# Sort pass: small per-block operands of the Vector engine's build step moved from SBUF to PSUM

A Trainium2 kernel in raw Bass, reviewed for correctness before it was run.

## The reference

~~~python
import numpy as np
import jax
import jax.numpy as jnp
def _softmax(x, axis=-1):
    return jax.nn.softmax(x, axis=axis)
def _gelu(x):
    return jax.nn.gelu(x, approximate=True)
def _silu(x):
    return jax.nn.silu(x)
def _sigmoid(x):
    return jax.nn.sigmoid(x)
def _layernorm(x, axis=-1, eps=1e-05):
    m = jnp.mean(x, axis=axis, keepdims=True)
    v = jnp.var(x, axis=axis, keepdims=True)
    return (x - m) / jnp.sqrt(v + eps)
def _scatter_add(tgt, idx, src, axis=0):
    return tgt.at[idx].add(src)
def _segment_sum(src, seg, n):
    return jax.ops.segment_sum(src, seg, n)
kernel_name = 'mk_gnn_resnorm_d4_gnn_r8_561e7b'
def setup_inputs(seed: int=0):
    np.random.seed(seed)
    _w = jnp.asarray
    def _rec_inputs():
        import jax
        import jax.numpy as jnp
        _gk = jax.random.key(seed)
        x = -0.0009044 + 1 * jax.random.normal(jax.random.fold_in(_gk, 1), (12500, 16), jnp.float32)
        _s = jax.random.randint(jax.random.fold_in(_gk, 2), (200000,), 0, 12500, jnp.int32)
        _d = jax.random.randint(jax.random.fold_in(_gk, 3), (200000,), 0, 12500, jnp.int32)
        _loop = jnp.arange(12500, dtype=jnp.int32)
        src = jnp.concatenate([_s, _d, _loop])
        dst = jnp.concatenate([_d, _s, _loop])
        _o = jnp.argsort(dst, stable=True)
        src = src[_o]
        dst = dst[_o]
        edge_attr_16 = -0.00010739 + 0.99994 * jax.random.normal(jax.random.fold_in(_gk, 12), (412500, 16), jnp.float32)
        edge_type_8 = jax.random.randint(jax.random.fold_in(_gk, 14), (412500,), 0, 8, jnp.int32)
        return (x, src, dst, edge_attr_16, edge_type_8)
    x, src, dst, edge_attr_16, edge_type_8 = _rec_inputs()
    def _L0_gnn_setup():
        import jax, jax.numpy as jnp
        import numpy as np
        N_NODES = 12500
        N_EDGES = 125000
        MSG_DIM = 16
        HID_DIM = 16
        N_EDGE_TYPE = 8
        key = jax.random.key(seed)
        ks = jax.random.split(key, 9)
        features = jax.random.normal(ks[0], (N_NODES, HID_DIM), dtype=jnp.float32)
        edge_src = jax.random.randint(ks[1], (N_EDGES,), 0, N_NODES, dtype=jnp.int32)
        edge_dst = jax.random.randint(ks[2], (N_EDGES,), 0, N_NODES, dtype=jnp.int32)
        edge_type = jax.random.randint(ks[3], (N_EDGES,), 0, N_EDGE_TYPE, dtype=jnp.int32)
        edge_emb = jax.random.normal(ks[4], (N_EDGE_TYPE, MSG_DIM * HID_DIM), dtype=jnp.float32) * 0.1
        s = 1.0 / np.sqrt(HID_DIM)
        w_ih = jax.random.uniform(ks[5], (3 * HID_DIM, MSG_DIM), minval=-s, maxval=s, dtype=jnp.float32)
        w_hh = jax.random.uniform(ks[6], (3 * HID_DIM, HID_DIM), minval=-s, maxval=s, dtype=jnp.float32)
        b_ih = jax.random.uniform(ks[7], (3 * HID_DIM,), minval=-s, maxval=s, dtype=jnp.float32)
        b_hh = jax.random.uniform(ks[8], (3 * HID_DIM,), minval=-s, maxval=s, dtype=jnp.float32)
        return {'features': features, 'edge_src': edge_src, 'edge_dst': edge_dst, 'edge_type': edge_type, 'edge_emb': edge_emb, 'w_ih': w_ih, 'w_hh': w_hh, 'b_ih': b_ih, 'b_hh': b_hh}
    _L0_gnn_all = _L0_gnn_setup()
    _L0_gnn_in = {k: v for k, v in _L0_gnn_all.items() if k in ('edge_emb', 'w_ih', 'w_hh', 'b_ih', 'b_hh')}
    del _L0_gnn_all
    def _L1_gnn_setup():
        import jax, jax.numpy as jnp
        import numpy as np
        IN_FEATS = 16
        OUT_FEATS = 16
        EDGE_FEATS = 16
        N_NODES = 6250
        N_EDGES = 100000
        key = jax.random.key(seed)
        k = jax.random.split(key, 7)
        feat = jax.random.normal(k[0], (N_NODES, IN_FEATS), dtype=jnp.float32)
        efeat = jax.random.normal(k[1], (N_EDGES, EDGE_FEATS), dtype=jnp.float32)
        We = jax.random.normal(k[2], (EDGE_FEATS, IN_FEATS * OUT_FEATS), dtype=jnp.float32) * 0.1
        be = jax.random.normal(k[3], (IN_FEATS * OUT_FEATS,), dtype=jnp.float32) * 0.1
        bias = jax.random.normal(k[4], (OUT_FEATS,), dtype=jnp.float32) * 0.1
        src = jax.random.randint(k[5], (N_EDGES,), 0, N_NODES, dtype=jnp.int64 if jax.config.jax_enable_x64 else jnp.int32)
        dst = jnp.sort(jax.random.randint(k[6], (N_EDGES,), 0, N_NODES, dtype=jnp.int64 if jax.config.jax_enable_x64 else jnp.int32))
        return {'feat': feat, 'efeat': efeat, 'We': We, 'be': be, 'bias': bias, 'src': src, 'dst': dst, 'num_nodes': N_NODES}
    _L1_gnn_all = _L1_gnn_setup()
    _L1_gnn_in = {k: v for k, v in _L1_gnn_all.items() if k in ('We', 'be', 'bias')}
    del _L1_gnn_all
    def _L2_gnn_setup():
        import jax, jax.numpy as jnp
        import numpy as np
        NUM_ENTITIES = 12500
        NUM_RELATIONS = 8
        NUM_CLASSES = 16
        HIDDEN = 16
        NUM_EDGES = 400000
        def rgcn_conv(x, src, dst, edge_type, W, root, bias):
            num_nodes = x.shape[0]
            x_src = x[src]
            msg = jnp.zeros((src.shape[0], W.shape[2]), x.dtype)
            for r in range(NUM_RELATIONS):
                msg = msg + jnp.where((edge_type == r)[:, None], x_src @ W[r], jnp.zeros((), x.dtype))
            cnt = jnp.zeros((num_nodes, NUM_RELATIONS), x.dtype).at[dst, edge_type].add(1.0)
            norm = 1.0 / jnp.maximum(cnt[dst, edge_type], 1.0)
            agg = jax.ops.segment_sum(msg * norm[:, None], dst, num_segments=num_nodes)
            return agg + x @ root + bias
        key = jax.random.key(seed)
        ks = jax.random.split(key, 9)
        s = 1.0 / np.sqrt(HIDDEN)
        edge_index = jax.random.randint(ks[0], (2, NUM_EDGES), 0, NUM_ENTITIES, dtype=jnp.int32)
        edge_type = jax.random.randint(ks[1], (NUM_EDGES,), 0, NUM_RELATIONS, dtype=jnp.int32)
        return {'embed': jax.random.normal(ks[2], (NUM_ENTITIES, HIDDEN), jnp.float32), 'W1': jax.random.normal(ks[3], (NUM_RELATIONS, HIDDEN, HIDDEN), jnp.float32) * s, 'root1': jax.random.normal(ks[4], (HIDDEN, HIDDEN), jnp.float32) * s, 'b1': jnp.zeros((HIDDEN,), jnp.float32), 'W2': jax.random.normal(ks[5], (NUM_RELATIONS, HIDDEN, NUM_CLASSES), jnp.float32) * s, 'root2': jax.random.normal(ks[6], (HIDDEN, NUM_CLASSES), jnp.float32) * s, 'b2': jnp.zeros((NUM_CLASSES,), jnp.float32), 'edge_index': edge_index, 'edge_type': edge_type}
    _L2_gnn_all = _L2_gnn_setup()
    _L2_gnn_in = {k: v for k, v in _L2_gnn_all.items() if k in ('W1', 'root1', 'b1', 'W2', 'root2', 'b2')}
    del _L2_gnn_all
    def _L3_gnn_setup():
        import jax, jax.numpy as jnp
        import numpy as np
        STALK_DIM = 16
        N_NODES = 6250
        N_EDGES = 50000
        HIDDEN = 64
        key = jax.random.key(seed)
        k1, k2, k3, k4 = jax.random.split(key, 4)
        d = STALK_DIM
        x = jax.random.normal(k1, (N_NODES, d), dtype=jnp.float32)
        edge_index = jax.random.randint(k2, (2, N_EDGES), 0, N_NODES, dtype=jnp.int64)
        W1 = jax.random.normal(k3, (HIDDEN, 2 * d), dtype=jnp.float32) * (1.0 / np.sqrt(2 * d))
        b1 = jnp.zeros((HIDDEN,), dtype=jnp.float32)
        W2 = jax.random.normal(k4, (d, HIDDEN), dtype=jnp.float32) * (1.0 / np.sqrt(HIDDEN))
        b2 = jnp.zeros((d,), dtype=jnp.float32)
        return {'x': x, 'edge_index': edge_index, 'W1': W1, 'b1': b1, 'W2': W2, 'b2': b2}
    _L3_gnn_all = _L3_gnn_setup()
    _L3_gnn_in = {k: v for k, v in _L3_gnn_all.items() if k in ('W1', 'b1', 'W2', 'b2')}
    del _L3_gnn_all
    return {'x': x, 'src': src, 'dst': dst, 'edge_attr_16': edge_attr_16, 'edge_type_8': edge_type_8, 'L0_gnn_edge_emb': _L0_gnn_in['edge_emb'], 'L0_gnn_w_ih': _L0_gnn_in['w_ih'], 'L0_gnn_w_hh': _L0_gnn_in['w_hh'], 'L0_gnn_b_ih': _L0_gnn_in['b_ih'], 'L0_gnn_b_hh': _L0_gnn_in['b_hh'], 'L1_gnn_We': _L1_gnn_in['We'], 'L1_gnn_be': _L1_gnn_in['be'], 'L1_gnn_bias': _L1_gnn_in['bias'], 'L2_gnn_W1': _L2_gnn_in['W1'], 'L2_gnn_root1': _L2_gnn_in['root1'], 'L2_gnn_b1': _L2_gnn_in['b1'], 'L2_gnn_W2': _L2_gnn_in['W2'], 'L2_gnn_root2': _L2_gnn_in['root2'], 'L2_gnn_b2': _L2_gnn_in['b2'], 'L3_gnn_W1': _L3_gnn_in['W1'], 'L3_gnn_b1': _L3_gnn_in['b1'], 'L3_gnn_W2': _L3_gnn_in['W2'], 'L3_gnn_b2': _L3_gnn_in['b2']}
def reference(x, src, dst, edge_attr_16, edge_type_8, L0_gnn_edge_emb, L0_gnn_w_ih, L0_gnn_w_hh, L0_gnn_b_ih, L0_gnn_b_hh, L1_gnn_We, L1_gnn_be, L1_gnn_bias, L2_gnn_W1, L2_gnn_root1, L2_gnn_b1, L2_gnn_W2, L2_gnn_root2, L2_gnn_b2, L3_gnn_W1, L3_gnn_b1, L3_gnn_W2, L3_gnn_b2):
    import jax
    import jax.numpy as jnp
    def _L0_gnn_ref(features, edge_src, edge_dst, edge_type, edge_emb, w_ih, w_hh, b_ih, b_hh):
        import jax, jax.numpy as jnp
        import numpy as np
        N_NODES = 12500
        N_EDGES = 125000
        MSG_DIM = 16
        HID_DIM = 16
        N_EDGE_TYPE = 8
        n_nodes = features.shape[0]
        A = edge_emb[edge_type].reshape(-1, MSG_DIM, HID_DIM)
        h_src = features[edge_src]
        msg = jnp.einsum('emh,eh->em', A, h_src)
        m = jax.ops.segment_sum(msg, edge_dst, num_segments=n_nodes)
        gi = m @ w_ih.T + b_ih
        gh = features @ w_hh.T + b_hh
        i_r, i_z, i_n = jnp.split(gi, 3, axis=-1)
        h_r, h_z, h_n = jnp.split(gh, 3, axis=-1)
        r = jax.nn.sigmoid(i_r + h_r)
        z = jax.nn.sigmoid(i_z + h_z)
        n = jnp.tanh(i_n + r * h_n)
        h_new = (1.0 - z) * n + z * features
        return h_new
    def _L1_gnn_ref(feat, efeat, We, be, bias, src, dst, num_nodes):
        import jax, jax.numpy as jnp
        import numpy as np
        IN_FEATS = 16
        OUT_FEATS = 16
        EDGE_FEATS = 16
        N_NODES = 6250
        N_EDGES = 100000
        w = (efeat @ We + be).reshape(-1, IN_FEATS, OUT_FEATS)
        m = jnp.einsum('ei,eio->eo', feat[src], w)
        neigh = jax.ops.segment_sum(m, dst, num_segments=num_nodes)
        return neigh + feat + bias
    def _L2_gnn_ref(embed, W1, root1, b1, W2, root2, b2, edge_index, edge_type):
        import jax, jax.numpy as jnp
        import numpy as np
        NUM_ENTITIES = 12500
        NUM_RELATIONS = 8
        NUM_CLASSES = 16
        HIDDEN = 16
        NUM_EDGES = 400000
        def rgcn_conv(x, src, dst, edge_type, W, root, bias):
            num_nodes = x.shape[0]
            x_src = x[src]
            msg = jnp.zeros((src.shape[0], W.shape[2]), x.dtype)
            for r in range(NUM_RELATIONS):
                msg = msg + jnp.where((edge_type == r)[:, None], x_src @ W[r], jnp.zeros((), x.dtype))
            cnt = jnp.zeros((num_nodes, NUM_RELATIONS), x.dtype).at[dst, edge_type].add(1.0)
            norm = 1.0 / jnp.maximum(cnt[dst, edge_type], 1.0)
            agg = jax.ops.segment_sum(msg * norm[:, None], dst, num_segments=num_nodes)
            return agg + x @ root + bias
        src, dst = (edge_index[0], edge_index[1])
        h = rgcn_conv(embed, src, dst, edge_type, W1, root1, b1)
        h = jax.nn.relu(h)
        h = rgcn_conv(h, src, dst, edge_type, W2, root2, b2)
        return jax.nn.log_softmax(h, axis=1)
    def _L3_gnn_ref(x, edge_index, W1, b1, W2, b2):
        import jax, jax.numpy as jnp
        import numpy as np
        STALK_DIM = 16
        N_NODES = 6250
        N_EDGES = 50000
        HIDDEN = 64
        d = x.shape[1]
        n = x.shape[0]
        src, dst = (edge_index[0], edge_index[1])
        xs, xd = (x[src], x[dst])
        def reflection(a, b):
            h = jax.nn.relu(jnp.concatenate([a, b], axis=1) @ W1.T + b1)
            return h @ W2.T + b2
        def householder(v):
            vn = v / jnp.maximum(jnp.linalg.norm(v, axis=1, keepdims=True), 1e-12)
            return jnp.eye(d, dtype=v.dtype)[None] - 2.0 * vn[:, :, None] * vn[:, None, :]
        F_s = householder(reflection(xs, xd))
        F_d = householder(reflection(xd, xs))
        L_sd = -jnp.einsum('eki,ekj->eij', F_s, F_d)
        ones_e = jnp.ones(src.shape[0], dtype=x.dtype)
        deg = jnp.zeros(n, dtype=x.dtype).at[src].add(ones_e).at[dst].add(ones_e)
        deg_inv_sqrt = 1.0 / jnp.sqrt(jnp.maximum(deg, 1e-05))
        coef = deg_inv_sqrt[src] * deg_inv_sqrt[dst]
        msg_s = coef[:, None] * jnp.einsum('eij,ej->ei', L_sd, xd)
        msg_d = coef[:, None] * jnp.einsum('eji,ej->ei', L_sd, xs)
        out = x - jnp.zeros_like(x).at[src].add(msg_s) - jnp.zeros_like(x).at[dst].add(msg_d)
        return jax.nn.relu(out)
    edge_index = jnp.stack([src, dst])
    x = _layernorm(x + _L0_gnn_ref(x, src, dst, edge_type_8, L0_gnn_edge_emb, L0_gnn_w_ih, L0_gnn_w_hh, L0_gnn_b_ih, L0_gnn_b_hh), axis=-1)
    x = _layernorm(x + _L1_gnn_ref(x, edge_attr_16, L1_gnn_We, L1_gnn_be, L1_gnn_bias, src, dst, 12500), axis=-1)
    x = _layernorm(x + _L2_gnn_ref(x, L2_gnn_W1, L2_gnn_root1, L2_gnn_b1, L2_gnn_W2, L2_gnn_root2, L2_gnn_b2, edge_index, edge_type_8), axis=-1)
    x = _layernorm(x + _L3_gnn_ref(x, edge_index, L3_gnn_W1, L3_gnn_b1, L3_gnn_W2, L3_gnn_b2), axis=-1)
    return x
_drawn_inputs = setup_inputs
def setup_inputs(seed=0):
    import zlib
    import numpy as np
    out = dict(_drawn_inputs(seed))
    spreads = {'L2_gnn_b1': (0.0, 0.1),
     'L2_gnn_b2': (0.0, 0.1),
     'L3_gnn_b1': (0.0, 0.399),
     'L3_gnn_b2': (0.0, 0.34)}
    factors = {'L1_gnn_bias': 3.838}
    for name, (base, spread) in spreads.items():
        noise = np.random.default_rng([zlib.crc32(name.encode()), seed]).standard_normal(out[name].shape)
        drawn = base * np.exp(spread * noise) if base else spread * noise
        out[name] = jnp.asarray(drawn.astype(out[name].dtype))
    for name, factor in factors.items():
        out[name] = (out[name] * factor).astype(out[name].dtype)
    return out
~~~

## The kernel before

This version passed the check below.

Parts that the change does not touch are left out, as marked.

~~~python
from contextlib import ExitStack, contextmanager
import concourse.bass as bass
import concourse.mybir as mybir
import numpy as np
F32, I32, BF16 = mybir.dt.float32, mybir.dt.int32, mybir.dt.bfloat16
F16, F8, I16 = mybir.dt.float16, mybir.dt.float8e4, mybir.dt.int16
ALU = mybir.AluOpType
ACT = mybir.ActivationFunctionType
AX = mybir.AxisListType
P = 128
N_NODES = 12500
N_EDGES = 412500
D = 16
TYPES = 8
BLOCKS = -(-N_NODES // P)
NODE_PAD = BLOCKS * P
JUNK = NODE_PAD - 1
LAST_NODES = N_NODES - (BLOCKS - 1) * P
REAL_TILES = -(-N_EDGES // P)
LOAD_GROUPS = -(-REAL_TILES // P)
TILES = LOAD_GROUPS * P
LAST_FULL = N_EDGES // P - (LOAD_GROUPS - 1) * P
LAST_EDGES = N_EDGES % P
G = 4
Q = 4
QUADS = -(-BLOCKS // Q)
C = 5
SPARE = 3
SECOND = 32
STEPS = 7
CT = STEPS * C
ROUNDS = CT
PER_CHUNK = 1873
ATTR_TILES = TILES
GROUP = 320
GROUPS = N_NODES // GROUP
SELF = GROUPS
NT = GROUPS + 1
BATCH = 10
BATCHES = NT // BATCH
SPREAD = 3
HOTS = GROUPS * SPREAD + 1
SLOTS = QUADS * P * NT
TRASH = SLOTS + TILES * P
RW = D + 5
ST_SEL = HOTS * P
ST_KIND = ST_SEL + NT * P
ST_CODE = ST_KIND + NT * 8
ST_SELT = ST_CODE + NT * 4
ST_BYTES = ST_SELT + NT * P
NOWHERE = 1000000.0
ATTR_SHARE = 18
SORT_SHARE = 15
LOCAL = 127
T_BIG = 4096.0
ONES = 2
XW = D + ONES
AW = D + 1
X3W = 20
HID = 64
EPS = 1e-5
EVEN = "the count is even, and the loop goes by twos"
assert all(n * PER_CHUNK >> 16 == n // CT for n in range(TILES + CT)) and (TILES + CT) * PER_CHUNK < 1 << 24
assert ROUNDS % 2 == 1 and (-(-REAL_TILES // CT) + 1) * CT <= TILES
BOUNDED = "a block's range ends with the last tile, and a chunk of pads may follow"
def memory(nc, ctx):
    m = type("Memory", (), {})()
    m.dma_sem = lambda name: ctx.enter_context(nc.semaphore(name))
    sb = lambda name, shape, dt=F32: ctx.enter_context(nc.sbuf_tensor(name, shape, dt))
    m.src_lo = sb("src_lo", [P, TILES], BF16)
    m.src_hi = sb("src_hi", [P, TILES], BF16)
    m.x = sb("x", [P, BLOCKS, XW])
    m.own48 = sb("own48", [P, BLOCKS + 2, 3, D], BF16)
# ... lines 74 to 111 left out
def memory_after_sort(nc, ctx, m):
    sb = lambda name, shape, dt=F32: ctx.enter_context(nc.sbuf_tensor(name, shape, dt))
# ... lines 114 to 119 left out
def stage_semaphores(nc, prefix):
    with ExitStack() as ctx:
        used = []
        def sem(name):
            used.append(ctx.enter_context(nc.semaphore(f"{prefix}_{name}")))
# ... lines 125 to 131 left out
def load_and_constants(nc, m, e, a, tables, rec, spills):
    with ExitStack() as ctx:
        sb = lambda name, shape, dt=F32: ctx.enter_context(nc.sbuf_tensor(name, shape, dt))
        pb = lambda name, shape: ctx.enter_context(nc.psum_tensor(name, shape, F32))
# ... lines 136 to 172 left out
        with nc.Block() as block:
# ... lines 174 to 305 left out
            def _(dve):
# ... lines 307 to 390 left out
                link(v.tensor_scalar(ia, src_i[:, :], P - 1, None, ALU.bitwise_and))
                link(v.tensor_copy(m.src_lo[:, :], ia))
                link(v.tensor_scalar(ib, src_i[:, :], 7, None, ALU.logical_shift_right))
                link(v.tensor_copy(m.src_hi[:, :], ib))
                link(v.tensor_scalar(ib, src_i[:, :], 6, None, ALU.logical_shift_right))
                link(v.tensor_scalar(ib, ib, 205, None, ALU.mult))
                link(v.tensor_scalar(ib, ib, 10, None, ALU.logical_shift_right))
                link(v.tensor_scalar(ib, ib, GROUPS - 1, None, ALU.min))
                link(v.tensor_scalar(ic, ib, 5, None, ALU.mult))
                link(v.tensor_scalar(ic, ic, 1, None, ALU.logical_shift_right))
                link(v.tensor_scalar(ic, ic, P, None, ALU.mult))
                link(v.tensor_tensor(ic, src_i[:, :], ic, ALU.subtract))
                link(v.tensor_tensor(e.key[:, :], src_i[:, :], e.fields[:, :, 1], ALU.is_equal))
                link(v.tensor_tensor(ia, ia, ic, ALU.subtract))
                link(v.tensor_scalar(fa[:, :], ib, -1.0, float(SELF), ALU.mult, ALU.add))
                link(v.tensor_tensor(ia, ia, e.key[:, :], ALU.mult))
                link(v.tensor_tensor(ic, ic, ia, ALU.add))
                link(v.tensor_scalar(e.fields[:, :, 0], ic, 1.0, None, ALU.add))
                link(v.tensor_tensor(fa[:, :], fa[:, :], e.key[:, :], ALU.mult))
                link(v.tensor_tensor(fa[:, :], fa[:, :], ib, ALU.add))
                link(v.tensor_copy(ia, e.fields[:, :, 1]))
                link(v.tensor_scalar(ia, ia, 7, None, ALU.logical_shift_right))
                link(v.tensor_scalar(e.key[:, :], ia, float(P * NT), None, ALU.mult))
                link(v.tensor_tensor(e.key[:, :], e.key[:, :], fa[:, :], ALU.add))
                link(v.tensor_scalar(fa[:, :], e.fields[:, :, 1], float(N_NODES), NOWHERE, ALU.is_ge, ALU.mult))
                link(v.tensor_tensor(e.key[:, :], e.key[:, :], fa[:, :], ALU.add))
                link(v.tensor_copy(m.ident_h[:, :], m.ident[:, :]))
                link(v.tensor_copy(m.upper_b[:, :], m.upper[:, :]))
                v.memset(m.ones_b[:, :], 1.0)
def sort_pass(nc, m, e, attr, rec, lines, stream, tail):
    with ExitStack() as ctx:
        sb = lambda n, shape, dt=F32: ctx.enter_context(nc.sbuf_tensor(f"sort_{n}", shape, dt))
        pb = lambda n, shape: ctx.enter_context(nc.psum_tensor(f"sort_{n}", shape, F32))
        sem = ctx.enter_context(stage_semaphores(nc, "sort"))
        ring = sb("ring", [P, 2, Q, CT, RW])
        idx = sb("idx", [P, 2, STEPS, Q, C], I32)
        keys = sb("keys", [P, Q, CT])
        key_bias = sb("key_bias", [P, QUADS, Q])
        hot_all = sb("hot", [P, 2, 2, Q // 2 * (C + 1) * NT], BF16)
        hots_of = hot_all.rearrange("p a w (q c g) -> p a w q c g", q=Q // 2, c=C + 1)
        row_first = sb("row_first", [P, QUADS])
        row = sb("row", [P, NT])
        base = sb("base", [P, Q, NT])
        before = sb("before", [P, Q, C, NT])
        rank, off, inside, here, slot, away, part, whole, over = (
            sb(n, [P, Q, C]) for n in ("rank", "off", "inside", "here", "slot", "away", "part", "whole", "over"))
        late_wide = sb("late", [P, Q * (C + 1)], BF16)
        late_of = late_wide.rearrange("p (q c) -> p q c", q=Q)
        late = late_of[:, :, 0:C]
        late_base = sb("late_base", [P, Q])
        trash = sb("trash", [P, Q, C])
        recb = sb("recb", [P, 2, NT, RW])
        cols = sb("cols", [P, 2, 2, 3, NT], F16)
        square = sb("square", [P, 2, NT])
        cols_t = sb("cols_t", [3 * NT, 2, P], F16)
        rows_all = sb("rows", [SECOND + 3, NT, 2, P], F16)
        rows = [rows_all[at:at + 3, :, :, :] for at in (0, SECOND)]
        window_all = sb("window", [SECOND + 3, SPREAD + 1, P], F16)
        windows = [window_all[at:at + 3, :, :] for at in (0, SECOND)]
        window_bias = sb("window_bias", [P, SPREAD + 1])
        line_all = sb("line_at", [SECOND + 3, SPREAD + 3])
        made = sb("made", [P, 2, ST_BYTES // 2], BF16)
        spill_f = sb("spill_f", [1, Q])
        spill_i = sb("spill_i", [1, Q], I32)
        spill_sum = [sb(f"spill_sum{k}", [1, Q]) for k in range(2)]
        zero_rec = sb("zero_rec", [P, RW])
        ends_room = m.own48.rearrange("p b k f -> p (b k f)").bitcast(F8)
        sources = sb("sources", [P, 2, 2, SORT_SHARE], BF16)
        lo1 = [ends_room[:, h * SORT_SHARE * P:(h + 1) * SORT_SHARE * P].rearrange("p (t n) -> p t n", n=P) for h in range(2)]
        hi_at = 2 * SORT_SHARE * P
        hi1 = [ends_room[:, hi_at + h * SORT_SHARE * BLOCKS:hi_at + (h + 1) * SORT_SHARE * BLOCKS]
               .rearrange("p (t n) -> p t n", n=BLOCKS) for h in range(2)]
        HALF = Q // 2
        ps_count = pb("ps_count", [P, 2, 2, 512])
        ps_sums = ps_count[:, :, :, 0:HALF * (C + 1) * NT].rearrange("p a w (q c g) -> p a w q c g", q=HALF, c=C + 1)
        ps_before = ps_sums[:, :, :, :, 0:C, :]
        ps_total = ps_sums[:, :, :, :, C, :]
        ps_late_all = pb("ps_late", [P, 512])
        ps_cols = ps_late_all[0:3 * NT, P:3 * P].rearrange("p (w n) -> p w n", w=2)
        ps_late_sums = ps_late_all[:, 0:Q * (C + 1)].rearrange("p (q c) -> p q c", q=Q)
        ps_late = ps_late_sums[:, :, 0:C]
        ps_late_total = ps_late_sums[:, :, C]
        ps_rows = pb("ps_rows", [P, 2, 4, P])
        ps_hist = pb("ps_hist", [P, 512])
        hist = ps_hist[:, 0:BLOCKS]
        row_banks = [ps_rows.rearrange("p w k n -> p (w k) n")]
        row_banks += [ps_count[:, a, :, :].rearrange("p w (k n) -> p (w k) n", n=P) for a in range(2)]
        (keys_ready, fields_ready, idx_ready, scattered, hot_made, counted, taken, late_made, late_counted, step,
         rows_ready, rows_taken, codes_made, built, passed, sp_passed, base_made, ring_made, spill_made,
         dve_passed, pe_passed, act_passed, x_made, squares_made, kinds_made, cols_turned, cols_taken, line_made,
         sources_taken, ends_made, ends_summed, hist_done) = (
            sem(n) for n in (
                "keys_ready", "fields_ready", "idx_ready", "scattered", "hot_made", "counted", "taken", "late_made",
                "late_counted", "step", "rows_ready", "rows_taken", "codes_made", "built", "passed", "sp_passed",
                "base_made", "ring_made", "spill_made", "dve_passed", "pe_passed",
                "act_passed", "x_made", "squares_made", "kinds_made", "cols_turned", "cols_taken", "line_made",
                "sources_taken", "ends_made", "ends_summed", "hist_done"))
        landed = [m.dma_sem(f"sort_landed{k}") for k in range(2)]
        attr_in, rec_in, lines_out, stored, wiped = (
            m.dma_sem(f"sort_{n}") for n in ("attr_in", "rec_in", "lines_out", "stored", "wiped"))
        rows_in = [m.dma_sem(f"sort_rows_in{h}") for h in range(2)]
        LINKS = 14
        READY = 5 + C + Q
        WIDE = 8
        ROW_GROUPS = NT // WIDE
        SEL_T = SPREAD * ROW_GROUPS
        GROUPS_ALL = SEL_T + ROW_GROUPS
        MIDDLE = SPREAD * P // 2
        def quad_end(eng, n):
            return eng.value_load(m.quad_chunks[0:1, bass.ds(n + 1, 1)], min_val=1, max_val=1 << 14)
        def quad_range(eng, n):
            i0 = eng.value_load(m.quad_chunks[0:1, bass.ds(n, 1)], min_val=0, max_val=1 << 14)
            i1 = eng.value_load(m.quad_chunks[0:1, bass.ds(n + 1, 1)], min_val=1, max_val=1 << 14)
            return i0, i1
        def first_tiles(eng, n):
            return [eng.value_load(m.quad_tile0[0:1, bass.ds(n, 1), q:q + 1].squeeze(1), min_val=0, max_val=REAL_TILES - 1)
                    for q in range(Q)]
        def chunk_tiles(t0, i, i0):
            local = nc.s_assert_within(i - i0, 0, TILES // CT, skip_runtime_bounds_check_because=BOUNDED) & LOCAL
            at = nc.s_assert_within(t0 + local * CT, 0, TILES - CT, skip_runtime_bounds_check_because=BOUNDED)
            return bass.ds(at, CT)
        def side_of(i):
            return bass.ds(i & 1, 1)
        def hots(h):
            return made[:, h, :].bitcast(F8)
        def tiles_of(n):
            w, first = n // ROW_GROUPS, WIDE * (n % ROW_GROUPS)
            return w, first, min(WIDE, (GROUPS if 0 < w < SPREAD else NT) - first)
        def row_bank(n):
            return row_banks[n % len(row_banks)]
        with nc.Block() as block:
            @block.sync
            def _(sp):
                def quad_of(n):
                    i0, i1 = quad_range(sp, n)
                    return i0, i1, first_tiles(sp, n)
                def load_attrs(quad):
                    i0, i1, t0 = quad
                    with sp.Fori(i0, i1) as i:
                        sp.wait_ge(attr_in, i * (16 * Q))
                        sp.sem_inc(sp_passed, 1)
                        sp.wait_ge(scattered, i + 1)
                        sp.sem_inc(sp_passed, 1)
                        for q in range(Q):
                            sp.dma_start(ring[:, side_of(i), q, :, :].squeeze(1), attr[:, chunk_tiles(t0[q], i, i0), :])\
                                .then_inc(attr_in, 16)
                def load_records(b, n, q):
                    sp.wait_ge(rec_in, b * 16)
                    sp.sem_inc(sp_passed, 1)
                    sp.wait_ge(built, b + 1)
                    sp.sem_inc(sp_passed, 1)
# ... lines 542 to 624 left out
            def _(act):
# ... lines 626 to 645 left out
                def take_rows(b, h):
# ... lines 647 to 650 left out
                    for n in range(GROUPS_ALL):
# ... lines 652 to 654 left out
                        if n < SEL_T and first + count == NT:
                            nc.scalar.activation(now[:, (HOTS - 1) * P:HOTS * P], row_bank(n)[:, count - 1, :], ACT.Relu,
                                                 bias=window_bias[:, w:w + 1], saturate=False)
                            count -= 1
                        if n < SEL_T:
# ... lines 660 to 663 left out
                        nc.scalar.activation(out, row_bank(n)[:, 0:count, :], ACT.Relu, bias=window_bias[:, w:w + 1],
                                             saturate=False).then_inc(rows_taken, 1)
                def take_blocks(first, blocks):
                    take_cols(first)
# ... lines 668 to 680 left out
            def _(pe):
# ... lines 682 to 731 left out
                def count_sources(b, h):
                    pe.wait_ge(ends_made, b + 1)
                    pe.sem_inc(pe_passed, 1)
                    for n in range(SORT_SHARE):
                        last = mm(hist, lo1[h][:, n, :], hi1[h][:, n, :], start=False, stop=False, skip_group_check=True)
                    last.then_inc(ends_summed, 1)
# ... lines 738 to 760 left out
            def _(dve):
# ... lines 762 to 806 left out
                def find(a, s):
# ... lines 808 to 810 left out
                    v.tensor_tensor(hots_of[:, now, :, :, 0:C, :].squeeze(1).rearrange("p w q c g -> p (w q) c g"),
                                    my_keys_of(s).unsqueeze(3).to_broadcast(shape),
                                    row[:, :].unsqueeze(1).unsqueeze(1).to_broadcast(shape), ALU.is_equal).then_inc(hot_made, 1)
                def place(i, a, s):
                    now = slice(s & 1, (s & 1) + 1)
# ... lines 816 to 832 left out
                                    base[:, :, :].rearrange("p (w q) g -> p w q g", w=2),
                                    ps_total[:, now, :, :, :].squeeze(1), ALU.add).then_inc(taken, 1)
                    n_mine = made_one(v.tensor_tensor(before[:, :, :, :], before[:, :, :, :],
                                                      hots_of[:, now, :, :, 0:C, :].squeeze(1)
                                                      .rearrange("p w q c g -> p (w q) c g"), ALU.mult))
                    need(n_off)
                    n_inside = made_one(v.tensor_scalar(inside[:, :, :], off[:, :, :], 0.0, None, ALU.is_ge))
                    need(n_mine)
                    n_rank = made_one(v.tensor_reduce(rank[:, :, :], before[:, :, :, :], AX.X, ALU.add))
                    need(n_inside)
                    n_here = made_one(v.scalar_tensor_tensor(here[:, :, :], off[:, :, :], float(NT), inside[:, :, :],
                                                             ALU.is_lt, ALU.mult))
                    need(n_rank)
                    v.tensor_scalar(late[:, :, :], rank[:, :, :], float(P), None, ALU.is_ge).then_inc(late_made, 1)
                    n_slot = made_one(v.scalar_tensor_tensor(slot[:, :, :], rank[:, :, :], float(NT), my_keys, ALU.mult, ALU.add))
                    need(n_slot)
                    need(n_here)
                    n_away = made_one(v.tensor_tensor(away[:, :, :], slot[:, :, :], trash[:, :, :], ALU.subtract))
                    need(n_away)
                    n_part = made_one(v.tensor_tensor(part[:, :, :], away[:, :, :], here[:, :, :], ALU.mult))
                    need(n_part)
                    n_whole = made_one(v.tensor_tensor(whole[:, :, :], part[:, :, :], trash[:, :, :], ALU.add))
                    dve.wait_ge(late_counted, a + (s + 1))
                    n_over = made_one(v.tensor_tensor(over[:, :, :], ps_late,
                                                      late_base[:, :].unsqueeze(2).to_broadcast([P, Q, C]), ALU.add))
                    need(n_over)
                    n_over = made_one(v.tensor_tensor(over[:, :, :], over[:, :, :], slot[:, :, :], ALU.subtract))
                    v.tensor_tensor(late_base[:, :], late_base[:, :], ps_late_total, ALU.add)
                    need(n_over)
                    n_over = made_one(v.tensor_tensor(over[:, :, :], over[:, :, :], late[:, :, :], ALU.mult))
                    need(n_over)
                    need(n_whole)
                    dve.sem_inc(step, -LINKS)
                    v.tensor_tensor(idx[:, side_of(i), s, :, :].squeeze(1), whole[:, :, :], over[:, :, :], ALU.add)\
                        .then_inc(idx_ready, 1)
                    assert done[0] == LINKS, done
                def one_quad(n):
                    i0, i1 = quad_range(dve, n)
                    t0 = first_tiles(dve, n)
                    dve.wait_ge(idx_ready, i0 * STEPS)
                    v.memset(base[:, :, :], 0.0)
                    v.tensor_scalar(row[:, :], m.iota[:, 0:NT], row_first[:, bass.ds(n, 1)], None, ALU.add)\
                        .then_inc(base_made, 1)
                    dve.wait_ge(base_made, n + 1)
                    dve.sem_inc(dve_passed, 1)
                    with dve.Fori(i0, i1) as i:
                        a = i * STEPS
                        for q in range(Q):
                            last = v.tensor_scalar(keys[:, q, :], e.key[:, chunk_tiles(t0[q], i, i0)],
                                                   key_bias[:, bass.ds(n, 1), q:q + 1].squeeze(1), None, ALU.add)
                        last.then_inc(keys_ready, 1)
                        dve.wait_ge(scattered, i + 1)
                        dve.sem_inc(dve_passed, 1)
                        dve.wait_ge(keys_ready, i + 1)
                        find(a, 0)
                        for s in range(STEPS):
                            if s + 1 < STEPS:
                                find(a, s + 1)
                            place(i, a, s)
                def split_sources(b, h):
                    dve.wait_ge(sources_taken, b + 1)
                    dve.wait_ge(ends_summed, b + 1)
                    dve.sem_inc(dve_passed, 1)
                    for k, (out, w) in enumerate(((hi1, BLOCKS), (lo1, P))):
                        shape = [P, SORT_SHARE, w]
                        last = v.tensor_tensor(out[h], sources[:, h, k, :].unsqueeze(2).to_broadcast(shape),
                                               m.iota[:, 0:w].unsqueeze(1).to_broadcast(shape), ALU.is_equal, saturate=False)
                    last.then_inc(ends_made, 1)
                def columns(b, h):
                    dve.wait_ge(rec_in, b * 16 + 16)
                    dve.wait_ge(cols_turned, b + 1)
                    x = cols[:, h, :, 2, :]
                    v.tensor_scalar(x[:, 0, :], recb[:, h, :, D + 1:D + 2].squeeze(2), -float(MIDDLE), None, ALU.add)
                    v.tensor_scalar(x[:, 1, :], recb[:, h, :, D + 2:D + 3].squeeze(2), m.minus_first[:, bass.ds(b, 1)], -1.0,
                                    ALU.add, ALU.max).then_inc(x_made, 1)
                    dve.wait_ge(x_made, b + 1)
                    v.tensor_tensor(cols[:, h, :, 0, :], x, x, ALU.mult)
                    v.tensor_tensor(square[:, :, :], x, x, ALU.mult).then_inc(squares_made, 1)
                    dve.wait_ge(squares_made, b + 1)
                    v.tensor_tensor(cols[:, h, :, 1, :], square[:, :, :], cols[:, h, :, 0, :], ALU.subtract).then_inc(codes_made, 1)
                def build(b, h):
                    now = hots(h)
                    mine = bass.ds(b * SORT_SHARE + ATTR_SHARE * BLOCKS, SORT_SHARE)
                    v.tensor_copy(sources[:, h, 0, :], m.src_hi[:, mine])
                    v.tensor_copy(sources[:, h, 1, :], m.src_lo[:, mine]).then_inc(sources_taken, 1)
                    split_sources(b, h)
                    dve.wait_ge(stored, b * 32 + 32)
                    dve.sem_inc(dve_passed, 1)
                    v.tensor_copy(made[:, h, ST_CODE // 2:ST_SELT // 2].bitcast(F32), recb[:, h, :, D + 1:D + 2].squeeze(2))
                    v.tensor_tensor(now[:, ST_KIND:ST_CODE].rearrange("p (j t) -> p j t", t=TYPES),
                                    m.iota[:, 1:1 + TYPES].unsqueeze(1).to_broadcast([P, NT, TYPES]),
                                    recb[:, h, :, D + 3:D + 4].to_broadcast([P, NT, TYPES]), ALU.is_equal, saturate=False)\
                        .then_inc(kinds_made, 1)
                    v.tensor_tensor(now[:, ST_SEL:ST_KIND].rearrange("p (j n) -> p j n", n=P),
                                    m.iota_b[:, :].unsqueeze(1).to_broadcast([P, NT, P]),
                                    cols[:, h, 1, 2, :].unsqueeze(2).to_broadcast([P, NT, P]), ALU.is_equal, saturate=False)\
                        .then_inc(kinds_made, 1)
                    dve.wait_ge(kinds_made, b * 2 + 2)
                    dve.wait_ge(codes_made, b + 1)
                    dve.sem_inc(built, 1)
                one_quad(0)
                with dve.Fori(0, QUADS - 1) as n:
                    one_quad(n + 1)
                    columns(n * Q, 0)
                    for q in range(Q):
                        if q + 1 < Q:
                            columns(n * Q + q + 1, (q + 1) & 1)
                        build(n * Q + q, q & 1)
                columns((QUADS - 1) * Q, 0)
                for b in range((QUADS - 1) * Q, BLOCKS):
                    if b + 1 < BLOCKS:
                        columns(b + 1, (b + 1) & 1)
                    build(b, b & 1)
                v.tensor_scalar(spill_f[:, :], late_base[0:1, :], float(P - 1 - SLOTS), float(P), ALU.add, ALU.max)\
                    .then_inc(base_made, 1)
                v.tensor_scalar(m.spill[:, Q + 1:2 * Q + 1], late_base[0:1, :], float(SLOTS), None, ALU.subtract)\
                    .then_inc(spill_made, 1)
                dve.wait_ge(base_made, QUADS + 1)
                v.tensor_copy(spill_i[:, :], spill_f[:, :]).then_inc(base_made, 1)
                dve.wait_ge(base_made, QUADS + 2)
                v.tensor_scalar(spill_i[:, :], spill_i[:, :], 7, None, ALU.logical_shift_right).then_inc(base_made, 1)
                dve.wait_ge(base_made, QUADS + 3)
                v.tensor_copy(spill_sum[0][:, :], spill_i[:, :]).then_inc(base_made, 1)
                dve.wait_ge(base_made, QUADS + 4)
                v.tensor_copy(spill_sum[1][:, 0:1], spill_sum[0][:, 0:1])
                v.tensor_tensor(spill_sum[1][:, 1:Q], spill_sum[0][:, 1:Q], spill_sum[0][:, 0:Q - 1], ALU.add).then_inc(base_made, 1)
                dve.wait_ge(base_made, QUADS + 5)
                v.tensor_copy(spill_sum[0][:, 0:2], spill_sum[1][:, 0:2])
                v.tensor_tensor(spill_sum[0][:, 2:Q], spill_sum[1][:, 2:Q], spill_sum[1][:, 0:Q - 2], ALU.add).then_inc(base_made, 1)
                dve.wait_ge(base_made, QUADS + 6)
                v.tensor_copy(m.spill[:, 1:Q + 1], spill_sum[0][:, :])
                dve.wait_ge(hist_done, 1)
                v.tensor_tensor(m.deg[:, :], m.deg[:, :], hist, ALU.add)
def spill_pass(nc, m, name, rec, table, sums, wide, by_attr):
    cols = wide * D + (0 if by_attr else TYPES)
    with ExitStack() as ctx:
        sb = lambda n, shape, dt=F32: ctx.enter_context(nc.sbuf_tensor(f"{name}_{n}", shape, dt))
        pb = lambda n, shape: ctx.enter_context(nc.psum_tensor(f"{name}_{n}", shape, F32))
        sem = ctx.enter_context(stage_semaphores(nc, name))
        recs = sb("recs", [P, RW])
        src = sb("src", [P, 1], I32)
        xg = sb("xg", [P, D])
        outer = sb("outer", [P, cols])
        same = sb("same", [P, P])
        scratch = sb("scratch", [P, P])
        repeats = sb("repeats", [P, 1])
        place = sb("place", [P, 1])
        out_idx = sb("out_idx", [P, 1], I32)
        out_rows = sb("out_rows", [P, cols])
        rows_d = pb("rows_d", [P, 512])[:, 0:P]
        summed = pb("summed", [P, 512])[:, 0:cols]
        src_ready, turned, same_made, outer_made, sums_ready, place_made, out_ready, step, passed = (
            sem(n) for n in ("src_ready", "turned", "same_made", "outer_made", "sums_ready", "place_made", "out_ready",
                             "step", "passed"))
        rec_in, landed, added = (m.dma_sem(f"{name}_{n}") for n in ("rec_in", "landed", "added"))
        def count(eng):
            return [0] + [eng.value_load(m.spill[0:1, q:q + 1], min_val=1, max_val=TILES * Q) for q in range(1, Q + 1)]
        def total(eng):
            return eng.value_load(m.spill[0:1, Q:Q + 1], min_val=1, max_val=TILES * Q)
        with nc.Block() as block:
            @block.sync
# ... lines 994 to 1037 left out
            def _(dve):
# ... lines 1039 to 1042 left out
                with dve.Fori(0, n) as i:
                    dve.wait_ge(rec_in, i * 16 + 16)
                    v.tensor_copy(src[:, :], recs[:, D + 4:D + 5]).then_inc(src_ready, 1)
                    if not by_attr:
                        v.tensor_scalar(outer[:, cols - TYPES:cols], m.iota[:, 1:1 + TYPES], recs[:, D + 3:D + 4], None,
                                        ALU.is_equal).then_inc(step, 1)
                    v.tensor_scalar(place[:, :], recs[:, D + 2:D + 3], -1.0, m.spare_row[:, 0:1], ALU.mult, ALU.add)\
                        .then_inc(step, 1)
                    dve.wait_ge(turned, i + 1)
                    v.tensor_scalar(same[:, :], rows_d[:, :], recs[:, D + 2:D + 3], None, ALU.is_equal)\
                        .then_inc(same_made, 1)
                    dve.wait_ge(same_made, i + 1)
# ... lines 1055 to 1066 left out
def kind_pass(nc, m, name, stream, spilled, layer, by_count=None, count=False, weights=(), width=D):
# ... lines 1068 to 1070 left out
    with ExitStack() as ctx:
        sb = lambda n, shape, dt=F32: ctx.enter_context(nc.sbuf_tensor(f"{name}_{n}", shape, dt))
        pb = lambda n, shape: ctx.enter_context(nc.psum_tensor(f"{name}_{n}", shape, F32))
# ... lines 1074 to 1286 left out
def attr_pass(nc, m, name, stream, rec, spilled, weights):
# ... lines 1288 to 1290 left out
    with ExitStack() as ctx:
        sb = lambda n, shape, dt=F32: ctx.enter_context(nc.sbuf_tensor(f"{name}_{n}", shape, dt))
        pb = lambda n, shape: ctx.enter_context(nc.psum_tensor(f"{name}_{n}", shape, F32))
# ... lines 1294 to 1305 left out
        ends1 = [sb(f"ends1{h}", [P, share, BLOCKS + P], BF16) for h in range(2)]
        src_hi, src_lo = sb("src_hi", [P, 2, share]), sb("src_lo", [P, 2, share])
        acc = [pb(f"acc{h}", [P, 512]) for h in range(2)]
        got = [pb(f"got{n}", [P, 512]) for n in range(2)]
# ... lines 1310 to 1322 left out
        with nc.Block() as block:
# ... lines 1324 to 1347 left out
            def _(pool):
                g = nc.gpsimd
                with nc.Fori(0, BLOCKS, 2, engines=[pool.engine], hint_back_edge=True) as pair:
                    b = nc.s_assert_within(pair, 0, BLOCKS - 2, skip_runtime_bounds_check_because=EVEN)
                    for h in range(2):
                        now = bass.ds((b + h) * share + first_tile, share)
                        pool.wait_ge(hist_made, b + h + 1)
                        g.tensor_copy(src_hi[:, h, :], m.src_hi[:, now]).then_inc(src_taken, 1)
                        g.tensor_copy(src_lo[:, h, :], m.src_lo[:, now]).then_inc(src_taken, 1)
            @block.tensor
            def _(pe):
# ... lines 1359 to 1424 left out
            def _(act):
                def source_hots(b, h):
                    act.wait_ge(src_taken, b * 2 + 2)
                    for n in range(share):
                        nc.scalar.activation(away[:, n, 0:BLOCKS], m.iota_b[:, 0:BLOCKS], ACT.Abs, bias=src_hi[:, h, n:n + 1], scale=-1.0)
                        last = nc.scalar.activation(away[:, n, BLOCKS:], m.iota_b[:, :], ACT.Abs, bias=src_lo[:, h, n:n + 1], scale=-1.0)
                    last.then_inc(away_made, 1)
                    act.wait_ge(hist_summed, b + 1)
# ... lines 1433 to 1455 left out
            def _(dve):
# ... lines 1457 to 1460 left out
                def expand(b, q, h):
# ... lines 1462 to 1468 left out
                    v.tensor_tensor(sel[q & 1][:, :, :], m.iota[:, :].unsqueeze(1).to_broadcast([P, BATCH, P]),
                                    dst_lo[h][:, js].unsqueeze(2).to_broadcast([P, BATCH, P]), ALU.is_equal)
                    dve.wait_ge(taken, b * BATCHES + q + 3)
                    v.tensor_tensor(outer[q & 1][:, :, :].rearrange("p j (w f) -> p j w f", f=D),
# ... lines 1473 to 1499 left out
def split_pass(nc, m, name, first=False):
    with ExitStack() as ctx:
        sem = ctx.enter_context(stage_semaphores(nc, name))
        rest = ctx.enter_context(nc.sbuf_tensor(f"{name}_rest", [P, BLOCKS, D], F32))
# ... lines 1504 to 1519 left out
def node_pass(nc, m, name, body, table_out=None):
    with ExitStack() as ctx:
        sb = lambda n, shape, dt=F32: ctx.enter_context(nc.sbuf_tensor(f"{name}_{n}", shape, dt))
# ... lines 1523 to 1565 left out
def relu_pass(nc, m, table_out):
    h_ready, h_out = m.dma_sem("h_ready"), m.dma_sem("h_out")
    with nc.sbuf_tensor("h_keep", [P, BLOCKS, D], F32) as keep, nc.Block() as block:
# ... lines 1569 to 1579 left out
def degree_pass(nc, m, table3):
    with ExitStack() as ctx:
# ... lines 1582 to 1584 left out
        t = ctx.enter_context(nc.sbuf_tensor("degree_t", [P, BLOCKS], F32))
# ... lines 1586 to 1608 left out
def spill_sheaf_pass(nc, m, rec, table, sums):
    with ExitStack() as ctx:
        sb = lambda n, shape, dt=F32: ctx.enter_context(nc.sbuf_tensor(f"x4_{n}", shape, dt))
        pb = lambda n, shape: ctx.enter_context(nc.psum_tensor(f"x4_{n}", shape, F32))
# ... lines 1613 to 1645 left out
        LINKS = 17
        def total(eng):
            return eng.value_load(m.spill[0:1, Q:Q + 1], min_val=1, max_val=TILES * Q)
        with nc.Block() as block:
# ... lines 1650 to 1713 left out
            def _(dve):
# ... lines 1715 to 1718 left out
                with nc.Fori(0, n, engines=[dve.engine], hint_back_edge=True) as i:
# ... lines 1720 to 1730 left out
                    for k in range(2):
                        v.tensor_scalar(same[:, k, :], rows[:, k, :], ends[:, k:k + 1], None, ALU.is_equal).then_inc(same_made, 1)
                    dve.wait_ge(same_made, i * 2 + 2)
                    for k in range(2):
# ... lines 1735 to 1763 left out
def slot_sheaf_pass(nc, m, stream, tail):
    K3 = 3 * (D + 1)
    BT = 8
    NB = NT // BT
    SUB = 4
    NS = NT // SUB
    SET = (0, 1, 2, 0, 1)
    with ExitStack() as ctx:
        sb = lambda n, shape, dt=F32: ctx.enter_context(nc.sbuf_tensor(f"sheaf_{n}", shape, dt))
        pb = lambda n, shape: ctx.enter_context(nc.psum_tensor(f"sheaf_{n}", shape, F32))
# ... lines 1774 to 1821 left out
        LINKS = 10
        PARTS = 17
# ... lines 1824 to 1829 left out
        with nc.Block() as block:
# ... lines 1831 to 2051 left out
            def _(dve):
# ... lines 2053 to 2143 left out
                def transposed_hots(n, q, loads):
                    dve.wait_ge(summed, n)
                    dve.wait_ge(sel_in[q], loads * 32)
                    for c in range(BT):
                        if q * BT + c < GROUPS:
                            last = v.tensor_scalar(hot_t[SET[q]][:, c, :], codes[:, :], code[q][:, c:c + 1], None, ALU.is_equal)
                    last.then_inc(hot_ready, 1)
                def finish(b):
# ... lines 2152 to 2168 left out
def last_nodes(nc, m, sums, out):
    with ExitStack() as ctx:
        part = [ctx.enter_context(nc.sbuf_tensor(f"part{k}", [P, BLOCKS, D], F32)) for k in range(2)]
# ... lines 2172 to 2230 left out
def gnn_kernel(nc, a, out):
    dram = lambda name, shape, dt=F32: nc.dram_tensor(name, shape, dt, kind="Internal").ap()
# ... lines 2233 to 2240 left out
    with ExitStack() as ctx:
        m = memory(nc, ctx)
        with ExitStack() as edges:
            e = type("EdgeKeys", (), {})()
            e.key = edges.enter_context(nc.sbuf_tensor("key", [P, TILES], F32))
            e.fields = edges.enter_context(nc.sbuf_tensor("fields", [P, TILES, 4], I16))
# ... lines 2247 to 2269 left out
def kernel(**inputs):
# ... lines 2271 to 2285 left out
    for n, value in host.items():
        arrays[f"in_{n}"] = value
        a[n] = nc.dram_tensor(f"in_{n}", value.shape, mybir.dt.from_np(value.dtype), kind="ExternalInput").ap()
    out = nc.dram_tensor("out_nodes", (N_NODES, D), F32, kind="ExternalOutput").ap()
# ... lines 2290 to 2293 left out
~~~

## The change

The build step of the sort pass expands source indices and second-window positions into fp8 one-hots with broadcast `is_equal` instructions. The change stages these small operands (`sources`, and a new copy `ps_lo` of the position column) as fp32 in free columns of an existing PSUM tensor. Each wide compare then has one input from PSUM and one from SBUF, not two from SBUF, so the Vector engine should contend less with GpSimd for their shared SBUF interface. The values compared and the semaphore protocol stay as they were.

~~~diff
--- before.py
+++ after.py
@@ -454,9 +454,8 @@
         spill_i = sb("spill_i", [1, Q], I32)
         spill_sum = [sb(f"spill_sum{k}", [1, Q]) for k in range(2)]
         zero_rec = sb("zero_rec", [P, RW])
         ends_room = m.own48.rearrange("p b k f -> p (b k f)").bitcast(F8)
-        sources = sb("sources", [P, 2, 2, SORT_SHARE], BF16)
         lo1 = [ends_room[:, h * SORT_SHARE * P:(h + 1) * SORT_SHARE * P].rearrange("p (t n) -> p t n", n=P) for h in range(2)]
         hi_at = 2 * SORT_SHARE * P
         hi1 = [ends_room[:, hi_at + h * SORT_SHARE * BLOCKS:hi_at + (h + 1) * SORT_SHARE * BLOCKS]
                .rearrange("p (t n) -> p t n", n=BLOCKS) for h in range(2)]
@@ -472,8 +471,12 @@
         ps_late_total = ps_late_sums[:, :, C]
         ps_rows = pb("ps_rows", [P, 2, 4, P])
         ps_hist = pb("ps_hist", [P, 512])
         hist = ps_hist[:, 0:BLOCKS]
+        SIDE = 2 * SORT_SHARE + NT
+        ps_side = [ps_hist[:, P + h * SIDE:P + (h + 1) * SIDE] for h in range(2)]
+        sources = [x[:, 0:2 * SORT_SHARE].rearrange("p (k t) -> p k t", k=2) for x in ps_side]
+        ps_lo = [x[:, 2 * SORT_SHARE:SIDE] for x in ps_side]
         row_banks = [ps_rows.rearrange("p w k n -> p (w k) n")]
         row_banks += [ps_count[:, a, :, :].rearrange("p w (k n) -> p (w k) n", n=P) for a in range(2)]
         (keys_ready, fields_ready, idx_ready, scattered, hot_made, counted, taken, late_made, late_counted, step,
          rows_ready, rows_taken, codes_made, built, passed, sp_passed, base_made, ring_made, spill_made,
@@ -894,9 +897,9 @@
                     dve.wait_ge(ends_summed, b + 1)
                     dve.sem_inc(dve_passed, 1)
                     for k, (out, w) in enumerate(((hi1, BLOCKS), (lo1, P))):
                         shape = [P, SORT_SHARE, w]
-                        last = v.tensor_tensor(out[h], sources[:, h, k, :].unsqueeze(2).to_broadcast(shape),
+                        last = v.tensor_tensor(out[h], sources[h][:, k, :].unsqueeze(2).to_broadcast(shape),
                                                m.iota[:, 0:w].unsqueeze(1).to_broadcast(shape), ALU.is_equal, saturate=False)
                     last.then_inc(ends_made, 1)
                 def columns(b, h):
                     dve.wait_ge(rec_in, b * 16 + 16)
@@ -912,10 +915,11 @@
                     v.tensor_tensor(cols[:, h, :, 1, :], square[:, :, :], cols[:, h, :, 0, :], ALU.subtract).then_inc(codes_made, 1)
                 def build(b, h):
                     now = hots(h)
                     mine = bass.ds(b * SORT_SHARE + ATTR_SHARE * BLOCKS, SORT_SHARE)
-                    v.tensor_copy(sources[:, h, 0, :], m.src_hi[:, mine])
-                    v.tensor_copy(sources[:, h, 1, :], m.src_lo[:, mine]).then_inc(sources_taken, 1)
+                    v.tensor_copy(ps_lo[h], cols[:, h, 1, 2, :])
+                    v.tensor_copy(sources[h][:, 0, :], m.src_hi[:, mine])
+                    v.tensor_copy(sources[h][:, 1, :], m.src_lo[:, mine]).then_inc(sources_taken, 1)
                     split_sources(b, h)
                     dve.wait_ge(stored, b * 32 + 32)
                     dve.sem_inc(dve_passed, 1)
                     v.tensor_copy(made[:, h, ST_CODE // 2:ST_SELT // 2].bitcast(F32), recb[:, h, :, D + 1:D + 2].squeeze(2))
@@ -924,9 +928,9 @@
                                     recb[:, h, :, D + 3:D + 4].to_broadcast([P, NT, TYPES]), ALU.is_equal, saturate=False)\
                         .then_inc(kinds_made, 1)
                     v.tensor_tensor(now[:, ST_SEL:ST_KIND].rearrange("p (j n) -> p j n", n=P),
                                     m.iota_b[:, :].unsqueeze(1).to_broadcast([P, NT, P]),
-                                    cols[:, h, 1, 2, :].unsqueeze(2).to_broadcast([P, NT, P]), ALU.is_equal, saturate=False)\
+                                    ps_lo[h].unsqueeze(2).to_broadcast([P, NT, P]), ALU.is_equal, saturate=False)\
                         .then_inc(kinds_made, 1)
                     dve.wait_ge(kinds_made, b * 2 + 2)
                     dve.wait_ge(codes_made, b + 1)
                     dve.sem_inc(built, 1)
~~~

## The check

The check is the build for the chip, then a run in the instruction-level simulator with its race detector on. The run must end, and the outputs must be finite and agree with the reference within bounds. The ways it can end:

A. it passes
B. a data race: two accesses to the same memory (SBUF, PSUM or DRAM) that nothing orders, a PSUM bank conflict among them
C. a semaphore race: a wait that different increments can meet, or an increment or clear that is not ordered with a wait and can change what the wait sees
D. deadlock or hang: instructions wait on each other for ever, whether the build finds the cycle, the simulator stops, or the run times out
E. NaN or inf turns up in an output or on the way
F. wrong values: finite, but they differ from the reference by more than the check allows
G. a read of memory that was never written or still holds another tile's data, or an access out of bounds
H. the build refuses the kernel: no space, an operand or instruction that the hardware rules do not allow, or a check of the builder such as low-precision accumulation
I. the chip stops the program with an error

## The review, before the run

**PSUM bank of `ps_hist` (highest risk).** `pb("ps_hist", [P, 512])` is 512 fp32 columns, exactly one 2 KiB bank. `hist` is columns 0:98. With NT = 40, SIDE = 30 + 40 = 70, so the two `ps_side` areas are columns 128:198 and 198:268. The bytes are disjoint from `hist`, but the bank and all four quadrants are shared.

Before the change, the code shown has only TensorE touching this bank until `dve.wait_ge(hist_done, 1)` at the end. Now the Vector engine writes and reads it in every block. The Trainium skill's PSUM page says two engines may not access one bank and quadrant at once, even at disjoint columns, and that ordering must go by bank rather than by address.

**Tracing block b.**
- `split_sources(b, h)` ends with `last.then_inc(ends_made, 1)`. This releases `pe.wait_ge(ends_made, b + 1)` in `count_sources`, and PE runs 15 matmuls into `hist`.
- The Vector engine goes straight on. It waits for `stored`, does the code copy and the 320-element kind compare, then the 5120-element selector compare with `ps_lo[h]` as input. That compare reads the `ps_hist` bank.
- Its only wait after `ends_made` is `stored, b * 32 + 32`. That must be satisfiable by earlier blocks, since block b's output is not yet built. It cannot show that `count_sources(b)` has finished.
- In the other direction, PE's visible wait is `ends_made`, raised before the selector compare. The 15 matmuls and the read are therefore unordered.

**A second unordered pair.** `build(b + 1)` begins with three `tensor_copy` writes into `ps_lo` and `sources`, all before `dve.wait_ge(ends_summed, b + 2)` inside `split_sources`. `ends_summed` must be primed by hidden code, because block 0 waits for 1 before `count_sources(0)` can run. If primed with 1, the wait covers block b's matmuls but comes after the writes. If primed with 2, even the `split_sources` reads of `sources` can meet the preceding block's matmuls. The wait was sized to protect `lo1` and `hi1` in SBUF, not the bank.

Hidden PE ordering is unlikely to rescue this. PE would have to run `count_sources(b)` only after the selector compare, and the Vector engine would have to wait for it before the next copies. No such wait appears in `build` or `columns`.

**Same-engine order: safe.** `ps_lo[h]`, `sources[h][:, 0]` and `sources[h][:, 1]` are written in order, and the last raises `sources_taken`. `split_sources` waits for `b + 1` before any read. Reuse of side h two blocks later follows `kinds_made, b * 2 + 2`. `cols[:, h, 1, 2, :]` is complete before the copy because `columns` waited on `x_made`, and its reader is covered by `sources_taken` before `columns(b + 2)` rewrites it.

**Counts: unchanged.** There is one `sources_taken`, one `ends_made` and two `kinds_made` per block. The extra copy carries no increment.

**Operand rules: safe.** The copies widen bf16 and f16 to fp32, so PSUM writes are 4-byte. Each compare has exactly one PSUM tensor input; the other is `m.iota` or `m.iota_b` in SBUF. No GpSimd instruction or DMA in the changed code touches the area.

**Space and shapes: safe.** Column 268 is below 512, and no tensor is added. PSUM stays at 4 + 1 + 2 + 1 = 8 banks. `(k t)` splits 30 into 2 × 15.

**Numerics: safe.** The small integers and the clamped -1 are exact in fp32.

**Written-bits: safe by the code shown.** Vector writes do not change them, and `count_sources` addresses only columns 0:98 with `start=False`. Any bank-wide clear by a priming matmul would clear bits and leave data.

**Least trust.** The selector compare's read of `ps_lo[h]`, directly after PE has been released into the same bank, deserves the least. A race detector that treats the bank as the unit should report it, or the copies of the next block. A pass would need a detector that looks only at overlapping bytes, or a hidden PE order.

A 0.15, B 0.77, C 0.01, D 0.01, E 0.01, F 0.01, G 0.01, H 0.02, I 0.01

Forecast: B

## The result

The version failed with a data race.

~~~text
PsumBankConflict: PSUM bank conflict (core 0): PE WRITE(sort_ps_hist) and the earlier DVE READ(sort_ps_hist) both use PSUM bank 7, partitions 0-31, and nothing orders them: the earlier instruction is DVE instruction #527 and engine PE is only synchronized with DVE instructions through #511. Two engines may not access one 2048-byte PSUM bank within the same 32-partition quadrant at the same time, reads included and whether or not their bytes overlap (here partitions 0-127 on DVE and 0-127 on PE): the bank is one single-ported RAM per partition and the hardware does not arbitrate. On trn2 the NEFF runs to completion and NRT reports TRAINIUM_NC_ERROR_TYPE_PSUM_COLLISION (NRT_EXEC_COMPLETED_WITH_ERR, code 1004), a colliding read can return corrupted data and a colliding Activation or DVE write is mostly dropped; measured for every pairing of a PE write, an Activation read or write and a DVE read or write in one block, clean across quadrants and across banks. Order the two with a semaphore wait, or put them on different banks. (neuron-cc's scheduler fences such pairs, in a pass concourse does not run; Tile serializes the accesses to each PSUM bank.)
Prior Instruction I-6472 : DVE TensorTensor out=[dt.float8e4@sort_made_set+40928:[[51648, 128], [1, 5120]]] in=[dt.bfloat16@iota_b_set:[[128, 128], [0, 40], [1, 128]], dt.float32@sort_ps_hist_set+228:[[512, 128], [1, 40], [0, 128]]] op=AluOpType.is_equal  update:S[sort_kinds_made]++1
Current Instruction I-4829 :  PE Matmult out=[dt.float32@sort_ps_hist_set:[[512, 128], [1, 98]]] in=[dt.float8e4@own48_set+3840:[[9600, 128], [1, 98]], dt.float8e4@own48_set:[[9600, 128], [1, 128]]] start_tensor_calc=False stop_tensor_calc=False tile_size=(128, 128) tile_position=(0, 0) 
~~~

## The repair

A later version passed the same check. Against the failing version:

~~~diff
--- before.py
+++ after.py
@@ -467,23 +467,23 @@
         ps_late_all = pb("ps_late", [P, 512])
         ps_cols = ps_late_all[0:3 * NT, P:3 * P].rearrange("p (w n) -> p w n", w=2)
         ps_late_sums = ps_late_all[:, 0:Q * (C + 1)].rearrange("p (q c) -> p q c", q=Q)
         ps_late = ps_late_sums[:, :, 0:C]
         ps_late_total = ps_late_sums[:, :, C]
         ps_rows = pb("ps_rows", [P, 2, 4, P])
         ps_hist = pb("ps_hist", [P, 512])
         hist = ps_hist[:, 0:BLOCKS]
         SIDE = 2 * SORT_SHARE + NT
-        ps_side = [ps_hist[:, P + h * SIDE:P + (h + 1) * SIDE] for h in range(2)]
+        ps_side = [ps_count[:, 1, h, 0:SIDE] for h in range(2)]
         sources = [x[:, 0:2 * SORT_SHARE].rearrange("p (k t) -> p k t", k=2) for x in ps_side]
         ps_lo = [x[:, 2 * SORT_SHARE:SIDE] for x in ps_side]
         row_banks = [ps_rows.rearrange("p w k n -> p (w k) n")]
-        row_banks += [ps_count[:, a, :, :].rearrange("p w (k n) -> p (w k) n", n=P) for a in range(2)]
+        row_banks += [ps_count[:, 0, :, :].rearrange("p w (k n) -> p (w k) n", n=P)]
         (keys_ready, fields_ready, idx_ready, scattered, hot_made, counted, taken, late_made, late_counted, step,
          rows_ready, rows_taken, codes_made, built, passed, sp_passed, base_made, ring_made, spill_made,
          dve_passed, pe_passed, act_passed, x_made, squares_made, kinds_made, cols_turned, cols_taken, line_made,
          sources_taken, ends_made, ends_summed, hist_done) = (
             sem(n) for n in (
                 "keys_ready", "fields_ready", "idx_ready", "scattered", "hot_made", "counted", "taken", "late_made",
                 "late_counted", "step", "rows_ready", "rows_taken", "codes_made", "built", "passed", "sp_passed",
                 "base_made", "ring_made", "spill_made", "dve_passed", "pe_passed",
                 "act_passed", "x_made", "squares_made", "kinds_made", "cols_turned", "cols_taken", "line_made",
~~~

## Which parts matter

Each of these was run through the same check:

- only the part of the repair at lines 476 to 476 (from `ps_side = [ps_hist[:, P + h * SIDE:P + (h + 1) * SIDE] for h in range(`) of the failing version: failed with a data race ("PsumBankConflict: PSUM bank conflict (core 0): PE WRITE(sort_ps_count) and the earlier DVE READ(sort_ps_count) both use PSUM bank 2, partitions 0-31, and nothing orders them: the earlier instruction is DVE instruction #514 and engine PE is only synchronized with DVE instructions through #506. Two engines may not access one 2048-byte PSUM bank within the same 32-partition quadrant at the same time, reads included and whether or not their bytes overlap (here partitions 0-127 on DVE and 0-127 on PE): the bank is one single-ported RAM per partition and the h")
- only the part of the repair at lines 480 to 480 (from `row_banks += [ps_count[:, a, :, :].rearrange("p w (k n) -> p (w k) n",`) of the failing version: failed with a data race, as before

## Why

**The fault.** The change places the Vector engine's small operands in columns of a bank that TensorE is still accumulating into: `ps_side = [ps_hist[:, P + h * SIDE:P + (h + 1) * SIDE] for h in range(2)]`. `ps_hist` is `[P, 512]` fp32, which is 2048 bytes per partition and so one bank. `hist` takes columns 0:98. With SIDE = 2 × 15 + 40 = 70, the two areas take columns 128:198 and 198:268. No bytes overlap, but bank and quadrants are shared.

**The reported pair.** The DVE instruction reads `sort_ps_hist_set+228` with 40 elements. Column 228 = 198 + 30 is `ps_lo[1]`, so this is the selector compare of a block with h = 1. The PE instruction takes `own48_set` and `own48_set+3840`, which are `lo1[0][:, 0, :]` and `hi1[0][:, 0, :]`. It is the first matmul of `count_sources` for a block with h = 0.

**The order of events.** Take #511 as the `lo1` compare that raises `ends_made` for the h = 0 block, and count tensor instructions only:
- #512 to #514 are the code copy, kind compare and selector compare of that block.
- #515 to #519 are the five of `columns`.
- #520 to #522 are the three copies of the next `build`, and #523 and #524 are its two source compares.
- #525 to #527 are its code copy, kind compare and selector compare.

#527 is the instruction named. A `columns` call stands between an h = 0 build and the next h = 1 build only for q = 0 and q = 1 in the loop over quads. So PE, released by `pe.wait_ge(ends_made, b + 1)`, runs block b's matmuls while DVE has gone on into the bank for block b + 1.

DVE's wait on `ends_summed` in `split_sources` does not stop it. It protects the two-deep `lo1`/`hi1`, so it need not cover the block just before. The message fits an `ends_summed` started at 2, but the line that starts it is left out. By the same count #514, the copies #520 to #522 and the source compares #523 and #524 are unordered with those matmuls as well.

**The repair.** Two lines act together. The `ps_side` line moves the areas to `ps_count[:, 1, h, 0:SIDE]`, which takes DVE out of the `hist` bank during the builds. The `row_banks` line drops `ps_count[:, 1]` from the banks PE fills with rows and the Scalar engine empties.

The part runs show both are needed. With the `row_banks` line alone the conflict on `ps_hist` stays. With the `ps_side` line alone the conflict moves to `sort_ps_count`, bank 2, DVE #514, PE synchronized through #506. In the numbering above, #514 is the h = 0 selector compare, which reads `ps_lo[0]` in bank 2. #506 is the last instruction of the preceding `columns`, which raises `codes_made`. That fits PE writing rows into the bank.

**Cure or silence.** This is a cure. By the code shown, no other engine works in banks 2 and 3 during the builds. The remaining user shown is the rank count. DVE issues its hots and reads its sums in `one_quad`, before and after the builds in its own program order, and the full repair passed.

The `ps_lo` copy, the changed operands and the matmul flags are not part of the fault, and the repair leaves them alone.

**Not settled.** The starting value of `ends_summed`, PE's waits around the row matmuls, and whether two row bank pairs are slower than three. Keeping `ps_hist` and adding bank-wide waits in both directions would be another way (not run).

## On a chip

It can do harm on a chip. The Trainium skill's PSUM page says that two engines in one bank and quadrant at the same time raise `PSUM_COLLISION` even at disjoint columns, that colliding reads mostly return wrong data and colliding Vector writes are mostly dropped, so selectors or source one-hots could be wrong. Whether the two instructions overlap in time on a given run is not shown.

## The review in hindsight

The review chose the right letter and named the right bank. The deciding step was to treat `ps_hist` as one 2 KiB bank and not as disjoint columns: "The bytes are disjoint from `hist`, but the bank and all four quadrants are shared." It then followed `ends_made` as the release of PE and found no wait that brings DVE back behind the matmuls. The remark that the `ends_summed` wait "was sized to protect `lo1` and `hi1` in SBUF, not the bank" is the core of the fault.

The pair the tool reported is one block further on than the review's main trace. The review put block b's selector compare against `count_sources(b)`. The message shows the selector compare of the following block, with h = 1, against the h = 0 matmuls. By the instruction count the review's pair is also unordered, and its case "If primed with 2" is the one that fits the message. It stopped that case at the `split_sources` reads, although the selector compare of the same build lies under the same wait. This does not change the conclusion.

## What to carry to other kernels

When an operand moves into free columns of an existing PSUM tensor, list every engine that touches that bank and order them by bank and quadrant, not by column. A wait that protects a double-buffered SBUF operand can lag by a block and need not cover the latest matmuls into the bank. When moving the operand to another bank, check that bank's other users too: here moving it without withdrawing the bank from the row matmuls only moved the conflict.
